# A change to a kernel

A Trainium2 kernel in raw Bass. Each change is traced through the code before it is run; then its result is given, and at the end why.

## The inputs

From the reference program:

~~~python
kernel_name = 'mk_early_fusion_embed_d1_tok_img256_r4_35f27a'
~~~

The reference program's inputs, by name, type and shape:

~~~text
x: float32 [8, 64, 64, 3]
x_txt: int32 [8, 512]
fside_BS_continuous_positions: float32 [8, 512]
L0_tok_fc0_w: float32 [3, 64]
L0_tok_fc0_b: float32 [64]
L0_tok_w1r: float32 [4, 64, 64, 16, 16]
L0_tok_w1i: float32 [4, 64, 64, 16, 16]
L0_tok_w2r: float32 [4, 64, 64, 16, 16]
L0_tok_w2i: float32 [4, 64, 64, 16, 16]
L0_tok_pw_w: float32 [4, 64, 64]
L0_tok_pw_b: float32 [4, 64]
L0_tok_gamma: float32 [4, 64]
L0_tok_beta: float32 [4, 64]
L0_tok_fc1_w: float32 [64, 128]
L0_tok_fc1_b: float32 [128]
L0_tok_fc2_w: float32 [128, 1]
L0_tok_fc2_b: float32 [1]
L0_txt_emb: float32 [64, 64]
L0_txt_locality_shapes: float32 [64, 4]
L0_txt_w1: float32 [128, 64, 7]
L0_txt_b1: float32 [128]
L0_txt_w2: float32 [64, 128, 5]
L0_txt_b2: float32 [64]
L0_txt_w3: float32 [1, 64, 3]
L0_txt_b3: float32 [1]
L0_txt_multiscale_widths: float32 [4]
L0_txt_scale_weights: float32 [4]
L0_attn_A_diag: float32 [64]
L0_attn_G_diag: float32 [64]
L0_attn_dt: float32 [64]
L0_attn_Bmat: float32 [64, 64, 2]
L0_attn_Cmat: float32 [64, 64, 2]
L0_attn_D: float32 [64]
L0_ffn_router_w1: float32 [64, 32]
L0_ffn_router_b1: float32 [32]
L0_ffn_router_w2: float32 [32, 6]
L0_ffn_router_b2: float32 [6]
L0_ffn_expert_w1: float32 [6, 64, 64]
L0_ffn_expert_b1: float32 [6, 64]
L0_ffn_expert_w2: float32 [6, 64, 64]
L0_ffn_expert_b2: float32 [6, 64]
L0_ffn_expert_w3: float32 [6, 64, 64]
L0_ffn_expert_b3: float32 [6, 64]
~~~

## The kernel

This version passes the check below. Parts that the changes do not touch are left out, as marked.

~~~python
from contextlib import ExitStack
import concourse.bass as bass
from concourse import mybir
import numpy as np
F32 = mybir.dt.float32
I32 = mybir.dt.int32
ALU = mybir.AluOpType
ACT = mybir.ActivationFunctionType
AX_X = mybir.AxisListType.X
P = 128
B, BP = 8, 4
X = Y = 64
C = D = 64
LAYERS = 4
KX, KY = 32, 16
PX = X * Y
NPAIR = X // 2
S = 512
ST = S // P
SCALES = 4
L = X + S
TILES = B * L // P
TT = B * ST
T = 16
CH = S // T
E, EP = 6, 3
EPS = 1e-5
TWO_PI_IN = 2 * np.pi * (1 - 2.0 ** -21)
NS = 8
NW = 8
WC = KX * C // 2
TILES_OF_CONSTANTS = {
# ... lines 33 to 39 left out
AT, WIDTH = {}, {}
# ... lines 41 to 46 left out
UNITS = 16
AT_STEP = {}
# ... lines 49 to 53 left out
    for _u in range(6):
        AT_STEP["out", 5 * _u + _k] = (10 + _u, _part)
AT_STEP["out", 31] = (UNITS, "p")
STEPS = KY + 2
FORWARD_X = [(2, 3), (4, 5), (6, 7), (8, 9), (10, 11), (12,), (13,), (14,), (15,)] + [()] * (STEPS - 9)
INVERSE_X = [()] * 9 + [(0, 1), (2, 3), (4, 5), (6, 7), (8, 9), (10, 11), (12, 13), (), (14, 15)]
READ_Z = [(), (0,), (1,), (2,), (3,)] + [()] * 5 + [(4, 5), (6, 7), (8, 9), (10, 11), (12, 13), (14,), (15,), ()]
ODD_POWERS = [(3, 1), (5, 3), (9, 4), (13, 3)]
POWER_ROUNDS = 8 + len(ODD_POWERS)
SCAN_AT = 23
GA = 8
def build_program(nc, xs, toks, pos, cmain, ctext, ctail, lconst, wspec, out):
    nc.disable_value_cache = True
    with ExitStack() as ctx:
        def sb(name, shape, dt=F32):
            return ctx.enter_context(nc.sbuf_tensor(name, shape, dt))
        def sem(name):
            return ctx.enter_context(nc.semaphore(name))
        hbuf = sb("hbuf", [P, BP, PX])
        abuf = sb("abuf", [P, 16, B * C])
        big = sb("big", [P, NW * WC + NS * 512])
        stage = sb("stage", [P, 6 * 512])
        tok = sb("tok", [P, TILES, D])
        amps = sb("amps", [P, TT, D])
        tv = sb("tv", [P, 12, TT])
# ... lines 79 to 90 left out
        banks = [ctx.enter_context(nc.psum_tensor(f"bank{i}", [P, 512], F32)) for i in range(8)]
        zdram = nc.dram_tensor("zdram", (KY, 8, 4, 16, 64), F32).ap()
        wring = big[:, 0:NW * WC].rearrange("p (n w) -> p n w", w=WC)
        spec = big[:, NW * WC:NW * WC + NS * 512].rearrange("p (s k b) -> p s k b", s=NS, b=B)
        af = [stage[:, 512 * i:512 * (i + 1)] for i in range(4)]
        zs = [stage[:, 512 * i:512 * (i + 1)] for i in range(2)]
        z2 = [stage[64 * (i % 2):64 * (i % 2) + 64, 512 * (2 + i // 2):512 * (3 + i // 2)] for i in range(4)]
        NY = 2
        ys = [stage[:, 512 * (4 + i):512 * (5 + i)] for i in range(NY)]
        OB = (4, 5, 6, 0, 1, 2)
        NO = len(OB)
        ab1 = abuf[:, :, :].rearrange("p a n -> p (a n)")
        hb1 = hbuf[:, :, :].rearrange("p a n -> p (a n)")
        sp1 = big[:, :]
        csts = {"main": cst, "text": ab1[:, 4608:4608 + WIDTH["text"]], "tail": ab1[:, 5632:5632 + WIDTH["tail"]]}
        def c(name, rows=slice(0, P), lo=0, n=None):
            tile, a, b = AT[name]
            return csts[tile][rows, a + lo:(b if n is None else a + lo + n)]
        xt = [big[:, NW * WC + 512 * i:NW * WC + 512 * (i + 1)] for i in range(4)]
        XB = (0, 1, 4, 5)
        const_in = sem("const_in")
        toks_in = sem("toks_in"); onehot = sem("onehot"); pad0 = sem("pad0")
        conv1_mm = sem("conv1_mm"); conv1_act = sem("conv1_act"); conv2_mm = sem("conv2_mm")
        conv2_act = sem("conv2_act"); ctx_mm = sem("ctx_mm"); emb_mm = sem("emb_mm"); emb_out = sem("emb_out")
        tvec = sem("tvec"); tact = sem("tact")
        tail_in = sem("tail_in"); text_in = sem("text_in")
        pos_in = sem("pos_in"); xd_ready = sem("xd_ready"); r_done = sem("r_done"); squared = sem("squared")
        exp_done = sem("exp_done"); sin_done = sem("sin_done"); product = sem("product"); e_free = sem("e_free")
        summed = sem("summed"); field_mm = sem("field_mm"); field_sb = sem("field_sb"); field_tr = sem("field_tr")
        field_out = sem("field_out"); vch = sem("vch"); dstep = sem("dstep"); pstep = sem("pstep")
        x_in = sem("x_in"); fc0_mm = sem("fc0_mm"); h_ready = sem("h_ready"); lc_in = sem("lc_in")
        w_in = [sem(f"w_in{i}") for i in range(NW)]
        t_mm = sem("t_mm"); xt_dve = sem("xt_dve"); xt_act = sem("xt_act"); f1_mm = sem("f1_mm"); af_dve = sem("af_dve"); af_act = sem("af_act")
        a_in = [sem(f"a_in{i}") for i in range(4)]
        f2_mm = sem("f2_mm"); s_act = sem("s_act"); s_dve = sem("s_dve"); mix_mm = sem("mix_mm")
        zs_ready = sem("zs_ready"); z_out = [sem(f"z_out{i}") for i in range(4)]
        z_in = [sem(f"z_in{i}") for i in range(4)]
        i1_mm = sem("i1_mm"); inverse_in = sem("inverse_in"); ys_ready = sem("ys_ready"); y_in = [sem(f"y_in{i}") for i in range(NY)]
        o_mm = sem("o_mm"); o_stats = sem("o_stats"); o_act = sem("o_act"); bn_dve = sem("bn_dve")
        bn_mm = sem("bn_mm"); bn_act = sem("bn_act")
        fc1_mm = sem("fc1_mm"); fc1_act = sem("fc1_act"); fc2_mm = sem("fc2_mm"); fc0_act = sem("fc0_act"); bn_rs = sem("bn_rs"); ft_ready = sem("ft_ready")
        img_in = sem("img_in")
        ln_dve = sem("ln_dve"); ln_act = sem("ln_act"); tp_mm = sem("tp_mm"); tp_out = sem("tp_out")
# ... lines 134 to 143 left out
        stored = sem("stored")
# ... lines 145 to 148 left out
        embt = sp1[:, 8192:8192 + TT * 68].rearrange("p (t e) -> p t e", e=68)
        xin = [sp1[0:6, PX * i:PX * (i + 1)] for i in range(2)]
        eb3, rb3 = (x[:, :, :].rearrange("p a n -> p (a n)").rearrange("p (t d) -> p t d", d=D) for x in (eb, rb))
        NH = 8
# ... lines 153 to 162 left out
        ph = ab1[:, 4608:4608 + 4 * P].rearrange("p (k n) -> p k n", n=P)
# ... lines 164 to 167 left out
        def power(e):
            return pm[:, 2 ** e - 1, :] if e <= 4 else ph[:, e - 5, :]
# ... lines 170 to 182 left out
        NM = EP * TILES // 4
# ... lines 184 to 187 left out
        w1t = tok
        def bc(v, n):
            return v.unsqueeze(2).to_broadcast([P, v.shape[1], n])
        def spectrum_parts(ky):
            src = banks[4 + ky % 2][:, :].rearrange("p (b k) -> p b k", b=BP)
            for part in range(2):
                for b2 in range(2):
                    yield (spec[64 * part:64 * part + 64, ky % NS, :, b2::2].rearrange("p k b -> p b k"),
                           src[64 * b2:64 * b2 + 64, :, 64 * part:64 * part + 64])
        def spectrum_room(eng, l, ky):
            eng.wait_ge(f2_mm, 16 * l + ky + 1)
            if ky >= NS:
                eng.wait_ge(mix_mm, 32 * l + NW + 2 * (ky - NS + 1))
        def rows_done(eng, l, g):
            eng.wait_ge(xt_dve, (GA + 16) * l + (2 * g + 2 if g < GA else GA + g + 1))
            if g >= GA:
                eng.wait_ge(xt_act, (16 - GA) * l + g - GA + 1)
        def y_done(eng, l, g):
            if g < GA:
                eng.wait_ge(af_dve, GA * l + g + 1)
            else:
                eng.wait_ge(af_act, (16 - GA) * l + g - GA + 1)
        def spectrum_done(eng, l, n):
            eng.wait_ge(s_dve, 8 * l + (n + 1) // 2)
            if n > 1:
                eng.wait_ge(s_act, 8 * l + n // 2)
        block = ctx.enter_context(nc.Block())
        @block.sync
        def _(sp):
            sp.dma_start(csts["text"], ctext).then_inc(text_in, 16)
            for b in range(B):
                if b >= 2:
                    sp.wait_ge(onehot, b - 1)
                sp.dma_start(toki[:, 512 * (b % 2):512 * (b % 2 + 1)], toks[b:b + 1, :].to_broadcast([P, S])
                             ).then_inc(toks_in, 16)
                sp.wait_ge(toks_in, 16 * (b + 1))
                if b in (0, 1, 3, 5):
                    bp = (b + 1) // 2
                    if bp >= 2:
                        sp.wait_ge(fc0_mm, 8 * (bp - 1))
                    sp.dma_start(xin[bp % 2], xs[bp]).then_inc(x_in, 16)
                    sp.wait_ge(x_in, 16 * (bp + 1))
            sp.dma_start(cst[:, :], cmain).then_inc(const_in, 16)
            with sp.Fori(0, LAYERS) as l:
                def weights(n):
                    used = sp.snap(32 * l + n + 1)
                    if n == 0:
                        moved = sp.snap(l + 1)
                        sp.wait_ge(inverse_in, moved)
                    sp.wait_ge(mix_mm, used)
                    sp.wait_ge(const_in, 16)
                    sp.dma_start(wring[:, n % NW, :], wspec[bass.ds(2 * KY * l + n, 1)].rearrange("l p n -> (l p) n")
                                 ).then_inc(w_in[n % NW], 16)
                def positions(i):
                    sp.dma_start(posb[:, :], pos[bass.ds(2 * l + i, 1), :].to_broadcast([P, S])).then_inc(pos_in, 16)
                for n in range(NW):
                    weights(n)
                started = sp.snap(16 * l + 1)
                halfway = sp.snap(8 * l + ST)
                sp.wait_ge(h_ready, started)
                sp.wait_ge(const_in, 16)
                positions(0)
                for g in range(16):
                    y_done(sp, l, g)
                    sp.dma_start(abuf[g::16, :, :].rearrange("p a n -> p (a n)"), af[g % 4]).then_inc(a_in[g % 4], 16)
                def z_read(ky):
                    stored, used = sp.snap(64 * (4 * l + ky // 4 + 1)), sp.snap(16 * l + ky - 3)
                    sp.wait_ge(z_out[ky % 4], stored)
                    if ky >= 4:
                        sp.wait_ge(i1_mm, used)
                    sp.dma_start(z2[ky % 4], zdram[ky].rearrange("k q (r b) o -> (k q r) (b o)", r=2)
                                 ).then_inc(z_in[ky % 4], 16)
                for step in range(STEPS):
                    if step < KY:
                        filled = sp.snap(16 * l + step + 1)
                        sp.wait_ge(zs_ready, filled)
                        for q in range(4):
                            sp.dma_start(zdram[step, :, q].rearrange("k m o -> m k o"),
# ... lines 266 to 271 left out
                    if step == 8:
                        sp.wait_ge(xd_ready, halfway)
                        sp.wait_ge(const_in, 16)
                        positions(1)
            sp.wait_ge(o_mm, 32 * LAYERS)
# ... lines 277 to 281 left out
            for b in range(B):
                sp.wait_ge(res, b + 1)
                sp.dma_start(out[b, X:L, :].rearrange("(t p) d -> p t d", p=P),
                             w1t[:, ST * b:ST * (b + 1), :]).then_inc(stored, 16)
            sp.wait_ge(res, B + 1)
            for b in range(B):
                sp.dma_start(out[b, 0:X, :], w1t[64 * (b % 2):64 * (b % 2) + 64, TT + b // 2, :]).then_inc(stored, 16)
            sp.wait_ge(stored, 32 * B)
        @block.gpsimd
        def _(pool):
            for i in range(2):
                nc.gpsimd.memset(oh[i], 0.0)
                nc.gpsimd.memset(g1[i], 0.0)
                nc.gpsimd.memset(g2[i], 0.0).then_inc(pad0, 1)
            nc.gpsimd.memset(ampr[:, 0, :], 0.0).then_inc(e_free, 1)
            nc.gpsimd.memset(ampr[:, 1, :], 0.0).then_inc(summed, 1)
            nc.gpsimd.memset(basis[:, :], 0.0).then_inc(field_mm, 1)
            nc.gpsimd.memset(fieldt[:, :], 0.0).then_inc(inverse_in, 1)
            pool.wait_ge(tvec, 1)
            G = nc.gpsimd.tensor_tensor
            with pool.Fori(0, LAYERS) as l:
                def unit_sum(m):
                    e, t = eb[:, m % 2, :], m // 2
                    pool.wait_ge(product, 16 * l + m + 1)
                    if m % 2 == 0:
                        pool.wait_ge(field_mm, 8 * l + t + 1)
                        G(basis[:, :], e[:, 0:S], e[:, S:2 * S], ALU.add).then_inc(e_free, 1)
                        nc.gpsimd.tensor_copy(ampr[:, t % 2, :], amps[:, bass.ds(8 * l + t, 1), :].rearrange("p a d -> p (a d)")
                                              ).then_inc(pstep, 1)
                    else:
                        G(e[:, 0:S], e[:, 0:S], e[:, S:2 * S], ALU.add).then_inc(pstep, 1)
                        pool.wait_ge(pstep, 16 * l + 2 * t + 2)
                        G(basis[:, :], basis[:, :], e[:, 0:S], ALU.add).then_inc(summed, 1)
                for m in range(UNITS):
                    if m == 4:
                        pool.wait_ge(h_ready, 16 * l + 16)
                        pool.dma_start(lcst[:, :], lconst[bass.ds(l, 1)].rearrange("l p n -> (l p) n")).then_inc(lc_in, 16)
                    unit_sum(m)
            for k, (w, u, t, n) in enumerate(((w1_t, un_t, tok[:, 0:TT, :], TT), (w1_i, un_i, tok[:, TT:TILES, :], TILES - TT))):
                pool.wait_ge(ln_dve, 2 * (k + 1))
                G(w, u, c("dvec").unsqueeze(1).to_broadcast([P, n, D]), ALU.mult).then_inc(pch, 1)
                pool.wait_ge(pch, k + 1)
                G(w, w, t, ALU.add).then_inc(skip, 1)
            for n in range(9):
                pool.wait_ge(gated, 4 * (n + 1))
                G(prod[n % 2][:, :, 1:4, :], prod[n % 2][:, :, 1:4, :], prod[n % 2][:, :, 4:7, :], ALU.add).then_inc(halved, 1)
        @block.vector
        def _(dve):
            links = [0]
            def link(ins):
                links[0] += 1
                ins.then_inc(vch, 1)
                dve.wait_ge(vch, links[0])
            V = nc.vector
            dve.wait_ge(text_in, 16)
            dve.wait_ge(pad0, 2)
            for b in range(B):
                i = b % 2
                dve.wait_ge(toks_in, 16 * (b + 1))
                if b >= 2:
                    dve.wait_ge(conv1_mm, b - 1)
                    dve.wait_ge(emb_mm, b - 1)
                t = toki[:, 512 * i:512 * (i + 1)]
                V.tensor_scalar(oh[i][0:64, 3:3 + S], t[0:64, :], c("vocab", slice(0, 64)), None, ALU.is_equal)
                V.tensor_scalar(oh[i][64:128, 2:2 + S], t[64:128, :], c("vocab", slice(64, 128)), None,
                                ALU.is_equal).then_inc(onehot, 1)
                if b >= 1:
                    dve.wait_ge(emb_mm, b)
                    V.tensor_copy(embt[:, ST * (b - 1):ST * b, :],
                                  banks[6][:, 0:ST * 68].rearrange("p (t e) -> p t e", e=68)).then_inc(emb_out, 1)
            dve.wait_ge(emb_mm, B)
            V.tensor_copy(embt[:, ST * (B - 1):ST * B, :],
                          banks[6][:, 0:ST * 68].rearrange("p (t e) -> p t e", e=68)).then_inc(emb_out, 1)
            dve.wait_ge(emb_out, B)
            lp = [embt[:, :, 64 + k] for k in range(4)]
            cen, ph, absw, amp, cxs = tv[:, 0], tv[:, 1], tv[:, 2], tv[:, 3], tv[:, 4]
            rw = [tv[:, 5 + s] for s in range(SCALES)]
            sw2 = tv[:, 10, 0:SCALES]
            link(V.tensor_scalar(tv[:, 9], lp[0], 0.05, None, ALU.mult))
            link(V.tensor_tensor(cen.rearrange("p (b t) -> p b t", t=ST), tv[:, 9].rearrange("p (b t) -> p b t", t=ST),
                                 c("bytepos").unsqueeze(1).to_broadcast([P, B, ST]), ALU.add))
            link(V.tensor_scalar(ph, lp[3], 0.5, 0.25, ALU.mult, ALU.add))
            link(V.tensor_scalar(tv[:, 9], lp[1], -1.0, None, ALU.mult))
            link(V.tensor_tensor(absw, lp[1], tv[:, 9], ALU.max))
            for s in range(SCALES):
                link(V.tensor_scalar(rw[s], absw, c("widths", lo=s, n=1), EPS, ALU.mult, ALU.add))
                link(V.reciprocal(rw[s], rw[s]))
            link(V.tensor_tensor(sw2, c("swts"), c("swts"), ALU.mult))
            dve.wait_ge(tact, 2)
            link(V.tensor_tensor(amp, cxs, tv[:, 11], ALU.mult))
            link(V.tensor_tensor(amps[:, :, :], embt[:, :, 0:D], bc(amp, D), ALU.mult))
            V.tensor_copy(tv[:, 9], amp).then_inc(tvec, 1)
            agd = c("agd")
            o = lambda i: co[:, i:i + 1]
            dve.wait_ge(tact, 3)
            dts = o(0)
            link(V.tensor_tensor(o(1), dts, agd[:, 0:1], ALU.mult))
            link(V.tensor_tensor(o(2), agd[:, 1:2], o(1), ALU.subtract))
            link(V.tensor_scalar(o(2), o(2), 0.0, None, ALU.max))
            link(V.tensor_tensor(o(3), o(1), o(2), ALU.add))
            link(V.tensor_tensor(o(4), o(3), o(3), ALU.mult))
# ... lines 383 to 390 left out
            link(V.memset(co[:, 10:14], 1.0))
            lo, hi = slice(0, 64), slice(64, 128)
            for col, top, bot in ((10, 8, 9), (11, 0, None), (12, 8, 0), (13, 9, None)):
                link(V.tensor_copy(co[lo, col:col + 1], co[lo, top:top + 1]))
                if bot is not None:
                    link(V.tensor_copy(co[hi, col:col + 1], co[hi, bot:bot + 1]))
            CHAINED = 32
            def basis_part(l, stage_name, step, chained):
                m, part = AT_STEP.get((stage_name, step), (0, ""))
                t, e, r = m // 2, eb[:, m % 2, :], rb[:, m % 2, :]
                def chain(ins):
                    chained[0] += 1
                    ins.then_inc(dstep, 1)
                    dve.wait_ge(dstep, CHAINED * l + chained[0])
                def of_byte(v):
                    return v[:, bass.ds(8 * l + t, 1)]
                if part == "u" and m % 2 == 0:
                    if m % 8 == 0:
                        dve.wait_ge(pos_in, 32 * l + 16 * (t // ST) + 16)
                    if m:
                        dve.wait_ge(squared, 16 * l + m)
                    V.tensor_scalar(xd[:, :], posb[:, :], of_byte(cen), None, ALU.subtract).then_inc(xd_ready, 1)
                    dve.wait_ge(xd_ready, 8 * l + t + 1)
                if "u" in part:
                    if m >= 2:
                        dve.wait_ge(product, 16 * l + m - 1)
                    for k in range(2):
                        ins = V.tensor_scalar(r[:, S * k:S * (k + 1)], xd[:, :], of_byte(rw[2 * (m % 2) + k]), of_byte(ph),
                                              ALU.mult, ALU.add)
                    chain(ins)
                if "r" in part:
                    chain(V.tensor_copy(kb[:, :].bitcast(I32), r))
                    V.tensor_tensor(r, r, kb[:, :].bitcast(I32), ALU.subtract).then_inc(r_done, 1)
                if "p" in part and m:
                    e, r = eb[:, (m - 1) % 2, :], rb[:, (m - 1) % 2, :]
                    dve.wait_ge(exp_done, 16 * l + m)
                    dve.wait_ge(sin_done, 16 * l + m)
                    for k in range(2):
                        s = 2 * ((m - 1) % 2) + k
                        ins = V.scalar_tensor_tensor(out=e[:, S * k:S * (k + 1)], in0=e[:, S * k:S * (k + 1)],
                                                     scalar=sw2[:, s:s + 1], in1=r[:, S * k:S * (k + 1)],
                                                     op0=ALU.mult, op1=ALU.mult)
                    ins.then_inc(product, 1)
# ... lines 434 to 447 left out
                def spectrum(ky):
                    spectrum_room(dve, l, ky)
                    for dst, src in spectrum_parts(ky):
                        ins = V.tensor_copy(dst, src)
                    ins.then_inc(s_dve, 1)
# ... lines 453 to 496 left out
            def power_round(i):
                dve.wait_ge(pw_mm, i)
                if i <= 8:
                    if i < 8:
                        V.tensor_copy(qm[i], banks[7][:, P:2 * P])
                    V.tensor_copy(power(i), banks[7][:, 0:P]).then_inc(pw_out, 1)
                else:
                    k, n = ODD_POWERS[i - 9]
                    V.tensor_copy(pm[:, k - 1:k - 1 + n, :], banks[7][:, 0:P * n].rearrange("p (k n) -> p k n", n=P)
                                  ).then_inc(pw_out, 1)
            im = c("cmat", lo=64, n=64)
            link(V.tensor_scalar(im, im, -1.0, None, ALU.mult))
            def layer_norm(src, dst, tmp, tiles, k):
                v = lambda i: lnv[:, i, tiles]
                link(V.reduce_sum(v(0), src, AX_X))
                link(V.tensor_scalar(v(1), v(0), 1.0 / D, None, ALU.mult))
                link(V.tensor_tensor(dst, src, bc(v(1), D), ALU.subtract))
                link(V.tensor_tensor(tmp, dst, dst, ALU.mult))
                link(V.reduce_sum(v(2), tmp, AX_X))
                V.tensor_scalar(v(3), v(2), 1.0 / D, EPS, ALU.mult, ALU.add).then_inc(ln_dve, 1)
                dve.wait_ge(ln_act, k)
                link(V.reciprocal(v(5), v(4)))
                V.tensor_tensor(dst, dst, bc(v(5), D), ALU.mult).then_inc(ln_dve, 1)
# ... lines 520 to 527 left out
            def image_tokens(half):
                dve.wait_ge(fc2_mm, 8 * (half + 1))
                for q in range(4):
                    r = slice(32 * q, 32 * q + 8)
                    ins = V.tensor_scalar(ft[half][r, :], banks[4 + half][r, :], c("fc2_b", r), None, ALU.add)
                ins.then_inc(ft_ready, 1)
            def step(j):
                dve.wait_ge(st_mm, j)
                V.tensor_tensor(sx4[:, :, :, j], banks[6][:, :].rearrange("p (g c) -> p g c", c=CH), sx4[:, :, :, j],
                                ALU.add).then_inc(st_out, 1)
            def span(i):
                if i == 0:
                    dve.wait_ge(st_out, T - 1)
                    V.tensor_copy(ends, sx4[:, :, :, T - 1]).then_inc(ke_out, 1)
                d = 2 ** i
                dve.wait_ge(ke_mm, i + 1)
                V.tensor_tensor(ends[:, :, d:CH], banks[7][:, 0:16 * (CH - d)].rearrange("p (g c) -> p g c", g=16),
                                ends[:, :, d:CH], ALU.add).then_inc(ke_out, 1)
# ... lines 546 to 602 left out
            link(V.tensor_reduce(mx, lg, axis=AX_X, op=ALU.max))
            V.tensor_tensor(lg, lg, bc(mx, E), ALU.subtract).then_inc(gate, 1)
            dve.wait_ge(gate_act, 1)
            link(V.reduce_sum(sm, pr, AX_X))
# ... lines 607 to 629 left out
            V.memset(gates[:, :, 0], 1.0)
            V.tensor_tensor(gates[:, :, 1:E + 1], gv[:, 0], gv[:, 3], ALU.add).then_inc(gate, 1)
            dve.wait_ge(gate, 3)
            for g in range(9):
                dve.wait_ge(gt_mm, g + 1)
                V.tensor_copy(gtt[:, 512 * g:512 * (g + 1)], banks[7 - g % 2][0:E, :]).then_inc(gt_out, 1)
            for n in range(10):
                if n < 9:
                    for t in range(4):
# ... lines 639 to 642 left out
                        V.tensor_tensor(prod[n % 2][:, t], banks[4 + t][:, 0:(E + 1) * D].rearrange("p (e d) -> p e d", d=D),
                                        gates[:, i, :].unsqueeze(2).to_broadcast([P, E + 1, D]), ALU.mult).then_inc(gated, 1)
                if n:
                    w = w1[:, 4 * n - 4:4 * n, :]
# ... lines 647 to 649 left out
                    dve.wait_ge(reduced, n)
                    V.tensor_tensor(w1t[:, 4 * n - 4:4 * n, :], w, h2[:, 4 * n - 4:4 * n, :], ALU.add).then_inc(res, 1)
        @block.scalar
        def _(act):
            A = nc.scalar.activation
            act.wait_ge(text_in, 16)
            act.wait_ge(pad0, 2)
            def lift(n):
                xg, bp = n % 8, n // 8
                act.wait_ge(fc0_mm, n + 1)
                A(hbuf[:, bp, 512 * xg:512 * (xg + 1)], banks[4 + n % 2][:, :], ACT.Identity,
                  bias=c("fc0_b")).then_inc(fc0_act, 1)
            for q in range(BP):
# ... lines 663 to 674 left out
                    lift(n)
            act.wait_ge(ctx_mm, BP)
            act.wait_ge(emb_out, B)
            A(tv[:, 4].rearrange("p (q i s) -> p q i s", q=BP, i=2),
              banks[7][:, 0:TT].rearrange("p (q s i) -> p q i s", q=BP, i=2), ACT.Sigmoid, bias=c("cb3")).then_inc(tact, 1)
            A(tv[:, 11], embt[:, :, 66], ACT.Sigmoid).then_inc(tact, 1)
            A(tv[:, 10, 8:9], c("agd", lo=2, n=1), ACT.Sigmoid).then_inc(tact, 1)
            act.wait_ge(fc0_act, 32)
            nc.scalar.copy(bn[:, 14:15], c("fc0_b")).then_inc(h_ready, 16)
            nc.scalar.copy(bn[:, 15:16], c("fc0_b")).then_inc(mix_mm, NW)
            def basis_part(l, stage_name, step):
                m, part = AT_STEP.get((stage_name, step), (0, ""))
                if part == "s":
                    if m % 2 == 0:
                        act.wait_ge(xd_ready, 8 * l + m // 2 + 1)
                        act.wait_ge(e_free, 8 * l + m // 2 + 1)
                    else:
                        act.wait_ge(summed, 8 * l + m // 2 + 1)
                    for k in range(2):
                        ins = A(eb[:, m % 2, S * k:S * (k + 1)], xd[:, :], ACT.Square,
                                scale=tv[:, 5 + 2 * (m % 2) + k, bass.ds(8 * l + m // 2, 1)])
                    ins.then_inc(squared, 1)
                if part == "p" and m < UNITS:
                    for f in (("exp", "sin"), ("sin", "exp"))[m % 2]:
                        if f == "exp":
                            act.wait_ge(squared, 16 * l + m + 1)
                            A(eb[:, m % 2, :], eb[:, m % 2, :], ACT.Exp, scale=-0.5).then_inc(exp_done, 1)
                        else:
                            act.wait_ge(r_done, 16 * l + m + 1)
                            A(rb[:, m % 2, :], rb[:, m % 2, :], ACT.Sin, scale=TWO_PI_IN).then_inc(sin_done, 1)
            def field_down(l, i):
                act.wait_ge(field_mm, 8 * l + 4 * i + 5)
                A(fieldt[:, :], banks[7][0:64, :], ACT.Copy).then_inc(field_sb, 1)
            def field_tokens(l, i):
                act.wait_ge(field_tr, 2 * l + i + 1)
                A(tok[:, bass.ds(8 * l + 4 * i, ST), :], banks[7][:, 0:ST * D].rearrange("p (t d) -> p t d", d=D),
                  ACT.Copy).then_inc(field_out, 1)
            with act.Fori(0, LAYERS) as l:
# ... lines 713 to 722 left out
                def spectrum(ky):
                    spectrum_room(act, l, ky)
                    for dst, src in spectrum_parts(ky):
                        ins = A(dst, src, ACT.Copy)
                    ins.then_inc(s_act, 1)
                def y_move(ky):
                    act.wait_ge(ys_ready, 16 * l + ky + 1)
                    act.dma_start(abuf[ky::16, :, :].rearrange("p a n -> p (a n)"), ys[ky % NY]).then_inc(y_in[ky % NY], 16)
                spectrum(1)
                for step in range(STEPS):
# ... lines 733 to 736 left out
                    for ky in INVERSE_X[step]:
                        act.wait_ge(i1_mm, 16 * l + ky + 1)
                        if ky >= NY:
                            act.wait_ge(y_in[ky % NY], 16 * (KY // NY * l + ky // NY))
# ... lines 741 to 760 left out
                for g in range(16):
                    px = hbuf[:, :, 256 * g:256 * (g + 1)]
                    A(px, px, ACT.Gelu, scale=bn[:, 11:12], bias=bn[:, 13:14]).then_inc(h_ready, 1)
                    if g == 2:
                        field_tokens(l, 1)
# ... lines 766 to 790 left out
            for m in range(NM + 1):
                if m < NM:
                    act.wait_ge(e1_mm, m + 1)
                    if m >= 4:
                        act.wait_ge(e2_mm, m - 3)
                    A(hr[m % 4], banks[m % 2][:, :], ACT.Relu, bias=c("eb1", lo=m % EP, n=1)).then_inc(e1_act, 1)
                if m:
                    act.wait_ge(e2_mm, m)
                    A(ha[:, 512 * (m - 1):512 * m], banks[2 + (m - 1) % 2][:, :], ACT.Relu,
                      bias=c("eb2", lo=(m - 1) % EP, n=1)).then_inc(e2_act, 1)
                if m == 1:
                    act.wait_ge(gate, 1)
# ... lines 803 to 807 left out
        def _(pe):
            mm, tr = nc.tensor.matmul, nc.tensor.transpose
            pe.wait_ge(text_in, 16)
            def lift(n):
                xg, bp = n % 8, n // 8
                if xg == 0:
                    pe.wait_ge(x_in, 16 * (bp + 1))
                if n >= 2:
                    pe.wait_ge(fc0_act, n - 1)
                mm(banks[4 + n % 2][:, :], c("fc0", slice(0, 6)), xin[bp % 2][:, 512 * xg:512 * (xg + 1)],
                   start=True, stop=True).then_inc(fc0_mm, 1)
            for q in range(BP):
                for i in range(2):
                    b = 2 * q + i
                    pe.wait_ge(onehot, b + 1)
                    if q:
                        pe.wait_ge(conv1_act, b - 1)
# ... lines 825 to 828 left out
                    if b >= 1:
                        pe.wait_ge(emb_out, b)
                    for st in range(ST):
                        ins = mm(banks[6][:, 68 * st:68 * (st + 1)], oh[i][0:64, 3 + P * st:3 + P * (st + 1)],
                                 c("emb", slice(0, 64)), start=True, stop=True)
                    ins.then_inc(emb_mm, 1)
                for n in range(8 * q, 8 * q + 4):
                    lift(n)
# ... lines 837 to 852 left out
                ins.then_inc(ctx_mm, 1)
            pe.wait_ge(const_in, 16)
            def field(l, t):
                pe.wait_ge(summed, 8 * l + t + 2)
                if t == ST:
                    pe.wait_ge(field_out, 2 * l + 1)
                mm(banks[7][0:D, :], ampr[:, t % 2, :], basis[:, :], start=(t % ST == 0), stop=(t % ST == ST - 1)
                   ).then_inc(field_mm, 1)
            def field_transpose(l, i):
                pe.wait_ge(field_sb, 2 * l + i + 1)
                for pt in range(ST):
                    ins = mm(banks[7][:, D * pt:D * (pt + 1)], fieldt[:, P * pt:P * (pt + 1)], c("ident", slice(0, D), n=D),
                             start=True, stop=True)
                ins.then_inc(field_tr, 1)
            def basis_part(l, stage_name, step):
                m, part = AT_STEP.get((stage_name, step), (0, ""))
                if "p" in part and m < UNITS and m % 2 and m >= 3:
                    field(l, (m - 3) // 2)
            with pe.Fori(0, LAYERS) as l:
                def to_rows(xp):
                    if xp % 2 == 0:
                        pe.wait_ge(h_ready, 16 * l + xp // 2 + 1)
                    if xp >= 4 and xp % 2 == 0:
                        rows_done(pe, l, xp // 2 - 2)
                    for bp in range(BP):
                        ins = tr(banks[XB[xp % 4]][:, P * bp:P * (bp + 1)], hbuf[:, bp, P * xp:P * (xp + 1)], c("ident"))
                    ins.then_inc(t_mm, 1)
# ... lines 880 to 895 left out
                def forward_x(ky):
                    if ky >= 2:
                        spectrum_done(pe, l, ky - 1)
                    for bp in range(BP):
                        ins = mm(banks[4 + ky % 2][:, P * bp:P * (bp + 1)], abuf[:, ky, P * bp:P * (bp + 1)],
                                 c("dft_x"), start=True, stop=True)
                    ins.then_inc(f2_mm, 1)
                def inverse_x(pair):
                    for ky in pair:
                        pe.wait_ge(z_in[ky % 4], 16 * (4 * l + ky // 4 + 1))
                    lo = 512 * (2 + pair[0] // 2 % 2)
                    for ky in pair:
                        if ky >= 2:
                            pe.wait_ge(ys_ready, 16 * l + ky - 1)
                        mm(banks[2 + ky % 2][:, :], c("idft_x", lo=P * (ky % 2), n=P), stage[:, lo:lo + 512],
                           start=True, stop=True).then_inc(i1_mm, 1)
                def pointwise(q):
                    xg, bp = q // BP, q % BP
                    mm(banks[OB[q % NO]][:, :], lcst[:, 0:P], hbuf[:, bp, 512 * xg:512 * (xg + 1)], start=True, stop=False)
                forward_x(0)
                forward_x(1)
                for ky in range(STEPS):
                    for nxt in FORWARD_X[ky]:
                        forward_x(nxt)
                    if ky < KY:
# ... lines 921 to 923 left out
                        for half in range(2):
                            n = 2 * ky + half
                            pe.wait_ge(w_in[n % NW], 16 * (2 * KY // NW * l + n // NW + 1))
                            for k in range(4 * half, 4 * half + 4):
                                for q in range(4):
# ... lines 929 to 935 left out
                    if ky >= KY:
                        if ky == KY:
                            pe.wait_ge(lc_in, 16 * (l + 1))
                            pe.wait_ge(zs_ready, 16 * (l + 1))
                        for q in range(2 * (ky - KY), 2 * (ky - KY) + 2):
# ... lines 941 to 1017 left out
            def head2(k):
                half, xg = k // 8, k % 8
                pe.wait_ge(fc1_act, 4 * k + 4)
                for q in range(4):
                    ins = mm(banks[4 + half][32 * q:32 * q + 8, :], c("fc2", lo=7 - xg, n=8), hid[(4 * k + q) % NH],
                             start=(xg == 0), stop=(xg == 7))
                ins.then_inc(fc2_mm, 1)
# ... lines 1025 to 1083 left out
            def cols(n):
                return u2t[:, 512 * n:512 * (n + 1)]
# ... lines 1086 to 1096 left out
            def gates_to_rows():
                pe.wait_ge(gate, 3)
                for g in range(9):
                    if g >= 2:
                        pe.wait_ge(gt_out, g - 1)
                    for k in range(4):
                        ins = tr(banks[7 - g % 2][0:E, P * k:P * (k + 1)], gates[:, 4 * g + k, 1:E + 1], c("ident"))
                    ins.then_inc(gt_mm, 1)
                pe.wait_ge(gt_out, 9)
            def outputs(n):
                for t in range(4):
                    if n:
                        pe.wait_ge(gated, 4 * (n - 1) + t + 1)
                    for k in range(EP):
                        m = EP * n + k
                        mm(banks[4 + t][:, D + P * k:D + P * (k + 1)], ha[:, 512 * m + P * t:512 * m + P * (t + 1)],
                           c("ew3", lo=P * k, n=P), start=True, stop=True)
                    mm(banks[4 + t][:, 0:D], gtt[:, 512 * n + P * t:512 * n + P * (t + 1)],
                       c("eb3", slice(64, 70)), start=True, stop=True).then_inc(e3_mm, 1)
# ... lines 1116 to 1137 left out
    ky = np.arange(KY)
# ... lines 1139 to 1161 left out
def kernel(**inputs):
# ... lines 1163 to 1171 left out
    def put(name, v, row=0, col=0):
        v = v.reshape(v.shape[0], -1)
        tile, lo, _ = AT[name]
        lo += col
        csts[tile][row:row + v.shape[0], lo:lo + v.shape[1]] = v
    dft_y, dft_x, idft_x, idft_y = spectra()
# ... lines 1178 to 1204 left out
    put("cb1", tx["b1"][:, None]); put("cb2", np.tile(tx["b2"][:, None], (2, 1)))
# ... lines 1206 to 1214 left out
    put("rw1", ff["router_w1"]); put("rb1", np.tile(ff["router_b1"][:, None], (4, 1)))
# ... lines 1216 to 1228 left out
    xs = a["x"].reshape(BP, 2, PX, 3).transpose(0, 1, 3, 2).reshape(BP, 6, PX)
# ... lines 1230 to 1233 left out
    args = [nc.dram_tensor(k, v.shape, mybir.dt.from_np(v.dtype), kind="ExternalInput").ap() for k, v in arrays.items()]
    out = nc.dram_tensor("out", (B, L, D), F32, kind="ExternalOutput").ap()
# ... lines 1236 to 1239 left out
~~~

## The check

Each version is built for the chip and then run in the instruction-level simulator with its race detector on. The run must end, and the outputs must be finite and agree with the reference within bounds. A version can fail by a data race, a semaphore race, a deadlock, NaN or inf, wrong values, a read of memory that it has not written, or a refusal by the build. The simulator fills memory that was never written with NaN and refuses most reads of bytes that still belong to an earlier tile.

## Change 1, to the kernel above

~~~diff
--- before.py
+++ after.py
@@ -57,7 +57,7 @@
 STEPS = KY + 2
 FORWARD_X = [(2, 3), (4, 5), (6, 7), (8, 9), (10, 11), (12,), (13,), (14,), (15,)] + [()] * (STEPS - 9)
 INVERSE_X = [()] * 9 + [(0, 1), (2, 3), (4, 5), (6, 7), (8, 9), (10, 11), (12, 13), (), (14, 15)]
-READ_Z = [(), (0,), (1,), (2,), (3,)] + [()] * 5 + [(4, 5), (6, 7), (8, 9), (10, 11), (12, 13), (14,), (15,), ()]
+READ_Z = [(), (0,), (1,), (2,), (3,), (), (), (), (), (4, 5), (6, 7), (8, 9), (10, 11), (12,), (13,), (14,), (15,), ()]
 ODD_POWERS = [(3, 1), (5, 3), (9, 4), (13, 3)]
 POWER_ROUNDS = 8 + len(ODD_POWERS)
 SCAN_AT = 23
@@ -94,7 +94,8 @@
         spec = big[:, NW * WC:NW * WC + NS * 512].rearrange("p (s k b) -> p s k b", s=NS, b=B)
         af = [stage[:, 512 * i:512 * (i + 1)] for i in range(4)]
         zs = [stage[:, 512 * i:512 * (i + 1)] for i in range(2)]
-        z2 = [stage[64 * (i % 2):64 * (i % 2) + 64, 512 * (2 + i // 2):512 * (3 + i // 2)] for i in range(4)]
+        z2 = [stage[:, 512 * (2 + i):512 * (3 + i)] for i in range(2)]
+        z2 += [big[:, NW * WC + 512 * i:NW * WC + 512 * (i + 1)] for i in range(6)]
         NY = 2
         ys = [stage[:, 512 * (4 + i):512 * (5 + i)] for i in range(NY)]
         OB = (4, 5, 6, 0, 1, 2)
@@ -109,7 +110,7 @@
         xt = [big[:, NW * WC + 512 * i:NW * WC + 512 * (i + 1)] for i in range(4)]
         XB = (0, 1, 4, 5)
         const_in = sem("const_in")
-        toks_in = sem("toks_in"); onehot = sem("onehot"); pad0 = sem("pad0")
+        toks_in = [sem(f"toks_in{i}") for i in range(2)]; onehot = sem("onehot"); pad0 = sem("pad0")
         conv1_mm = sem("conv1_mm"); conv1_act = sem("conv1_act"); conv2_mm = sem("conv2_mm")
         conv2_act = sem("conv2_act"); ctx_mm = sem("ctx_mm"); emb_mm = sem("emb_mm"); emb_out = sem("emb_out")
         tvec = sem("tvec"); tact = sem("tact")
@@ -118,13 +119,13 @@
         exp_done = sem("exp_done"); sin_done = sem("sin_done"); product = sem("product"); e_free = sem("e_free")
         summed = sem("summed"); field_mm = sem("field_mm"); field_sb = sem("field_sb"); field_tr = sem("field_tr")
         field_out = sem("field_out"); vch = sem("vch"); dstep = sem("dstep"); pstep = sem("pstep")
-        x_in = sem("x_in"); fc0_mm = sem("fc0_mm"); h_ready = sem("h_ready"); lc_in = sem("lc_in")
+        x_in = [sem(f"x_in{i}") for i in range(2)]; fc0_mm = sem("fc0_mm"); h_ready = sem("h_ready"); lc_in = sem("lc_in")
         w_in = [sem(f"w_in{i}") for i in range(NW)]
         t_mm = sem("t_mm"); xt_dve = sem("xt_dve"); xt_act = sem("xt_act"); f1_mm = sem("f1_mm"); af_dve = sem("af_dve"); af_act = sem("af_act")
         a_in = [sem(f"a_in{i}") for i in range(4)]
         f2_mm = sem("f2_mm"); s_act = sem("s_act"); s_dve = sem("s_dve"); mix_mm = sem("mix_mm")
         zs_ready = sem("zs_ready"); z_out = [sem(f"z_out{i}") for i in range(4)]
-        z_in = [sem(f"z_in{i}") for i in range(4)]
+        z_in = [sem(f"z_in{i}") for i in range(8)]
         i1_mm = sem("i1_mm"); inverse_in = sem("inverse_in"); ys_ready = sem("ys_ready"); y_in = [sem(f"y_in{i}") for i in range(NY)]
         o_mm = sem("o_mm"); o_stats = sem("o_stats"); o_act = sem("o_act"); bn_dve = sem("bn_dve")
         bn_mm = sem("bn_mm"); bn_act = sem("bn_act")
@@ -215,18 +216,25 @@
         @block.sync
         def _(sp):
             sp.dma_start(csts["text"], ctext).then_inc(text_in, 16)
-            for b in range(B):
+            def ids(b):
                 if b >= 2:
                     sp.wait_ge(onehot, b - 1)
                 sp.dma_start(toki[:, 512 * (b % 2):512 * (b % 2 + 1)], toks[b:b + 1, :].to_broadcast([P, S])
-                             ).then_inc(toks_in, 16)
-                sp.wait_ge(toks_in, 16 * (b + 1))
-                if b in (0, 1, 3, 5):
-                    bp = (b + 1) // 2
-                    if bp >= 2:
-                        sp.wait_ge(fc0_mm, 8 * (bp - 1))
-                    sp.dma_start(xin[bp % 2], xs[bp]).then_inc(x_in, 16)
-                    sp.wait_ge(x_in, 16 * (bp + 1))
+                             ).then_inc(toks_in[b % 2], 16)
+            def image(bp):
+                if bp >= 2:
+                    sp.wait_ge(fc0_mm, 8 * (bp - 1))
+                sp.dma_start(xin[bp % 2], xs[bp]).then_inc(x_in[bp % 2], 16)
+            ids(0)
+            ids(1)
+            image(0)
+            image(1)
+            for b in range(2, 6):
+                ids(b)
+            image(2)
+            ids(6)
+            ids(7)
+            image(3)
             sp.dma_start(cst[:, :], cmain).then_inc(const_in, 16)
             with sp.Fori(0, LAYERS) as l:
                 def weights(n):
@@ -251,12 +259,11 @@
                     y_done(sp, l, g)
                     sp.dma_start(abuf[g::16, :, :].rearrange("p a n -> p (a n)"), af[g % 4]).then_inc(a_in[g % 4], 16)
                 def z_read(ky):
-                    stored, used = sp.snap(64 * (4 * l + ky // 4 + 1)), sp.snap(16 * l + ky - 3)
+                    stored = sp.snap(64 * (4 * l + ky // 4 + 1))
                     sp.wait_ge(z_out[ky % 4], stored)
-                    if ky >= 4:
-                        sp.wait_ge(i1_mm, used)
-                    sp.dma_start(z2[ky % 4], zdram[ky].rearrange("k q (r b) o -> (k q r) (b o)", r=2)
-                                 ).then_inc(z_in[ky % 4], 16)
+                    sp.wait_ge(const_in, 16)
+                    sp.dma_start(z2[ky // 2][64 * (ky % 2):64 * (ky % 2) + 64, :],
+                                 zdram[ky].rearrange("k q (r b) o -> (k q r) (b o)", r=2)).then_inc(z_in[ky % 8], 16)
                 for step in range(STEPS):
                     if step < KY:
                         filled = sp.snap(16 * l + step + 1)
@@ -335,9 +342,9 @@
             V = nc.vector
             dve.wait_ge(text_in, 16)
             dve.wait_ge(pad0, 2)
-            for b in range(B):
+            def one_hots(b):
                 i = b % 2
-                dve.wait_ge(toks_in, 16 * (b + 1))
+                dve.wait_ge(toks_in[i], 16 * (b // 2 + 1))
                 if b >= 2:
                     dve.wait_ge(conv1_mm, b - 1)
                     dve.wait_ge(emb_mm, b - 1)
@@ -349,31 +356,11 @@
                     dve.wait_ge(emb_mm, b)
                     V.tensor_copy(embt[:, ST * (b - 1):ST * b, :],
                                   banks[6][:, 0:ST * 68].rearrange("p (t e) -> p t e", e=68)).then_inc(emb_out, 1)
-            dve.wait_ge(emb_mm, B)
-            V.tensor_copy(embt[:, ST * (B - 1):ST * B, :],
-                          banks[6][:, 0:ST * 68].rearrange("p (t e) -> p t e", e=68)).then_inc(emb_out, 1)
-            dve.wait_ge(emb_out, B)
-            lp = [embt[:, :, 64 + k] for k in range(4)]
-            cen, ph, absw, amp, cxs = tv[:, 0], tv[:, 1], tv[:, 2], tv[:, 3], tv[:, 4]
-            rw = [tv[:, 5 + s] for s in range(SCALES)]
-            sw2 = tv[:, 10, 0:SCALES]
-            link(V.tensor_scalar(tv[:, 9], lp[0], 0.05, None, ALU.mult))
-            link(V.tensor_tensor(cen.rearrange("p (b t) -> p b t", t=ST), tv[:, 9].rearrange("p (b t) -> p b t", t=ST),
-                                 c("bytepos").unsqueeze(1).to_broadcast([P, B, ST]), ALU.add))
-            link(V.tensor_scalar(ph, lp[3], 0.5, 0.25, ALU.mult, ALU.add))
-            link(V.tensor_scalar(tv[:, 9], lp[1], -1.0, None, ALU.mult))
-            link(V.tensor_tensor(absw, lp[1], tv[:, 9], ALU.max))
-            for s in range(SCALES):
-                link(V.tensor_scalar(rw[s], absw, c("widths", lo=s, n=1), EPS, ALU.mult, ALU.add))
-                link(V.reciprocal(rw[s], rw[s]))
-            link(V.tensor_tensor(sw2, c("swts"), c("swts"), ALU.mult))
-            dve.wait_ge(tact, 2)
-            link(V.tensor_tensor(amp, cxs, tv[:, 11], ALU.mult))
-            link(V.tensor_tensor(amps[:, :, :], embt[:, :, 0:D], bc(amp, D), ALU.mult))
-            V.tensor_copy(tv[:, 9], amp).then_inc(tvec, 1)
+            one_hots(0)
+            one_hots(1)
             agd = c("agd")
             o = lambda i: co[:, i:i + 1]
-            dve.wait_ge(tact, 3)
+            dve.wait_ge(tact, 1)
             dts = o(0)
             link(V.tensor_tensor(o(1), dts, agd[:, 0:1], ALU.mult))
             link(V.tensor_tensor(o(2), agd[:, 1:2], o(1), ALU.subtract))
@@ -394,6 +381,30 @@
                 link(V.tensor_copy(co[lo, col:col + 1], co[lo, top:top + 1]))
                 if bot is not None:
                     link(V.tensor_copy(co[hi, col:col + 1], co[hi, bot:bot + 1]))
+            for b in range(2, B):
+                one_hots(b)
+            dve.wait_ge(emb_mm, B)
+            V.tensor_copy(embt[:, ST * (B - 1):ST * B, :],
+                          banks[6][:, 0:ST * 68].rearrange("p (t e) -> p t e", e=68)).then_inc(emb_out, 1)
+            dve.wait_ge(emb_out, B)
+            lp = [embt[:, :, 64 + k] for k in range(4)]
+            cen, ph, absw, amp, cxs = tv[:, 0], tv[:, 1], tv[:, 2], tv[:, 3], tv[:, 4]
+            rw = [tv[:, 5 + s] for s in range(SCALES)]
+            sw2 = tv[:, 10, 0:SCALES]
+            link(V.tensor_scalar(tv[:, 9], lp[0], 0.05, None, ALU.mult))
+            link(V.tensor_tensor(cen.rearrange("p (b t) -> p b t", t=ST), tv[:, 9].rearrange("p (b t) -> p b t", t=ST),
+                                 c("bytepos").unsqueeze(1).to_broadcast([P, B, ST]), ALU.add))
+            link(V.tensor_scalar(ph, lp[3], 0.5, 0.25, ALU.mult, ALU.add))
+            link(V.tensor_scalar(tv[:, 9], lp[1], -1.0, None, ALU.mult))
+            link(V.tensor_tensor(absw, lp[1], tv[:, 9], ALU.max))
+            for s in range(SCALES):
+                link(V.tensor_scalar(rw[s], absw, c("widths", lo=s, n=1), EPS, ALU.mult, ALU.add))
+                link(V.reciprocal(rw[s], rw[s]))
+            link(V.tensor_tensor(sw2, c("swts"), c("swts"), ALU.mult))
+            dve.wait_ge(tact, 3)
+            link(V.tensor_tensor(amp, cxs, tv[:, 11], ALU.mult))
+            link(V.tensor_tensor(amps[:, :, :], embt[:, :, 0:D], bc(amp, D), ALU.mult))
+            V.tensor_copy(tv[:, 9], amp).then_inc(tvec, 1)
             CHAINED = 32
             def basis_part(l, stage_name, step, chained):
                 m, part = AT_STEP.get((stage_name, step), (0, ""))
@@ -653,6 +664,7 @@
         def _(act):
             A = nc.scalar.activation
             act.wait_ge(text_in, 16)
+            A(tv[:, 10, 8:9], c("agd", lo=2, n=1), ACT.Sigmoid).then_inc(tact, 1)
             act.wait_ge(pad0, 2)
             def lift(n):
                 xg, bp = n % 8, n // 8
@@ -678,7 +690,6 @@
             A(tv[:, 4].rearrange("p (q i s) -> p q i s", q=BP, i=2),
               banks[7][:, 0:TT].rearrange("p (q s i) -> p q i s", q=BP, i=2), ACT.Sigmoid, bias=c("cb3")).then_inc(tact, 1)
             A(tv[:, 11], embt[:, :, 66], ACT.Sigmoid).then_inc(tact, 1)
-            A(tv[:, 10, 8:9], c("agd", lo=2, n=1), ACT.Sigmoid).then_inc(tact, 1)
             act.wait_ge(fc0_act, 32)
             nc.scalar.copy(bn[:, 14:15], c("fc0_b")).then_inc(h_ready, 16)
             nc.scalar.copy(bn[:, 15:16], c("fc0_b")).then_inc(mix_mm, NW)
@@ -811,7 +822,7 @@
             def lift(n):
                 xg, bp = n % 8, n // 8
                 if xg == 0:
-                    pe.wait_ge(x_in, 16 * (bp + 1))
+                    pe.wait_ge(x_in[bp % 2], 16 * (bp // 2 + 1))
                 if n >= 2:
                     pe.wait_ge(fc0_act, n - 1)
                 mm(banks[4 + n % 2][:, :], c("fc0", slice(0, 6)), xin[bp % 2][:, 512 * xg:512 * (xg + 1)],
@@ -902,12 +913,11 @@
                     ins.then_inc(f2_mm, 1)
                 def inverse_x(pair):
                     for ky in pair:
-                        pe.wait_ge(z_in[ky % 4], 16 * (4 * l + ky // 4 + 1))
-                    lo = 512 * (2 + pair[0] // 2 % 2)
+                        pe.wait_ge(z_in[ky % 8], 16 * (2 * l + ky // 8 + 1))
                     for ky in pair:
                         if ky >= 2:
                             pe.wait_ge(ys_ready, 16 * l + ky - 1)
-                        mm(banks[2 + ky % 2][:, :], c("idft_x", lo=P * (ky % 2), n=P), stage[:, lo:lo + 512],
+                        mm(banks[2 + ky % 2][:, :], c("idft_x", lo=P * (ky % 2), n=P), z2[ky // 2],
                            start=True, stop=True).then_inc(i1_mm, 1)
                 def pointwise(q):
                     xg, bp = q // BP, q % BP
~~~

### Trace

1. Hunks in order.
- `READ_Z`: pairs (4,5) to (10,11) move one step earlier, to steps 9 to 12. 12 goes to step 13, 13 stays at 14, 14 at 15, 15 at 16.
- `z2`: eight full-height tiles: two in `stage` (1024:2048), six in `big` at `NW * WC + 512 * i`.
- `toks_in`, `x_in`: two semaphores each; `z_in`: eight.
- Sync queue prologue: `ids`, `image` replace the loop; completion waits go.
- `z_read`: `i1_mm` wait removed, `const_in` wait added, new destination and semaphore.
- - Vector prologue: `one_hots(0)`, `one_hots(1)`, the `co` chain, `one_hots(2..7)`, then the `tv` chain; `tact` thresholds change.
- Scalar: the `agd` sigmoid moves first.
- PE: `x_in[bp % 2]`, `z_in[ky % 8]`, moving operand `z2[ky // 2]`.

2. `READ_Z` length. Entries 0 to 4, four empties at 5 to 8, then nine entries at 9 to 17: 18 = `STEPS`. Each of 0..15 appears once. Every read is at or after its store step: 11 is stored at step 11 and read at 12; 12 is read at 13, 15 at 16. No read precedes the store that its `z_out` wait needs.

3. Layout. `spec` has 64*8 = 512 elements per slot from 8192, so `z2[2+i]` is exactly spec slot i, i = 0..5. Ky 4,5 go to slot 0; 6,7 to 1; 8,9 to 2; 10,11 to 3; 12,13 to 4; 14,15 to 5. `xt` is also slots 0..3, and `embt` (8192 to 10368) covers slots 0..4. `stage` tiles keep exactly the old bytes for ky 0..3. Rows `64 * (ky % 2)` put the pair in one 128-row tile, which matches the old pairing used with `idft_x`. The matmul has 128 rows in each operand, 512 columns, one bank: legal.

4. Does the DMA overwrite a spectrum not yet mixed? Slot 0 last holds ky 8. At step 9 the sync queue first waits `zs_ready` >= 16l+10, which follows the mix of ky 9; matmuls complete in program order, so the mix of ky 8 is finished. Slot 1 (ky 9): step 10, value 16l+11. Slot 2 (ky 10): step 11. Slot 3 (ky 11): step 12, 16l+13. Slot 4 (ky 12): step 13, 16l+14. Slot 5 (ky 13): step 15, 16l+16. Each has at least one mix of margin. Slots 6 and 7, which ky 14 and 15 still need, are untouched. The spectrum copies into slots 0..5 precede those mixes through `spectrum_done` in the forward path. The mix itself is partly left out, but `spectrum_room` confirms its slot use by `ky % NS`.

5. Who overwrites `z2[2..7]` next? Next layer, `xt` is filled after `t_mm`, whose transposes come after the last `inverse_x` (14,15) on PE, so `t_mm` implies those reads are complete. Slots 4 and 5 are refilled by the spectra of ky 4 and 5, behind `f2_mm`. After layer 3 the sync queue waits `o_mm` >= 128. Scratch writes to this area in the left-out lines 453 to 496 and 741 to 760 cannot be checked.

6. Removed `i1_mm` wait: it protected z2 reuse within a layer. Each pair now has its own tile, so nothing within a layer reuses one. It also ordered semaphore counts; that is the next check.

7. `z_in[ky % 8]`: two increments of 16 per layer, threshold 16*(2l + ky//8 + 1): layer 0 gives 16, 32; layer 1 gives 48, 64; layer 3 gives 112, 128. Could ky+8's DMA increment before PE has waited for ky? Ky 8 and 9 are issued at step 11, behind `zs_ready` 16l+12, so PE has mixed 11 and already waited for 0,1 at step 9. Ky 10, 11 at step 12: PE waited for 2,3 at step 10. Ky 12 at step 13, behind mix 13: PE waited for 4,5 at step 11. Ky 13 at step 14. Ky 14 at step 15 behind mix 15: 6,7 were waited for at step 12. Ky 15 likewise. Next layer's ky 0 is behind next layer's mixes. Two DMAs in flight never share one semaphore, the danger that the Trainium skill's DMA page describes.

8. `z_out`: at step 9 the wait for ky 4 is 64*(4l+2), while ky 8's stores on `z_out[0]` are already issued. Can those fill the count? `zs` has two buffers, so ky 6 cannot be written until ky 4's stores have drained; that wait lies in left-out lines, but the reuse needs it and the former step 10 read was equally after ky 8's stores. The move by one step adds no new in-flight pair: for ky 5, ky 9's stores at step 9 precede its wait in both orders. For ky 10 the next user of `z_out[2]` is ky 14, later than step 12.

9. Progress of the z pipeline. PE step 11 needs reads of sync step 9; 13 needs step 11; 14 needs 12; 15 needs step 14 (`zs_ready` 16l+15), as before; 17 needs 16. No read became later than before, and one backward wait is gone. `const_in` stays at 16 for good, so the added wait never blocks after the load.

10. Token ids. Slot 0: ids(0), then ids(2) after `onehot` >= 1. Vector waits `toks_in[0]` >= 16, 32, 48, 64 for b = 0, 2, 4, 6; slot 1 is alike. `onehot` >= 1 means both slot-0 reads (the first completes ahead of the incrementing one) and the wait for 16 are past. ids(7) waits `onehot` >= 6, after b = 5. Closed for both race kinds.

11. Images. image(2) waits `fc0_mm` >= 8, image(3) >= 16, so xin reads are finished and PE's wait for 16 on that `x_in` is past. PE thresholds: bp 0 and 1 need 16, bp 2 and 3 need 32. Removed final `x_in` wait: `weights` overwrites xin only after `mix_mm` gets NW from the scalar copy behind `fc0_act` >= 32, which PE reached after waiting on every image. Closed.

12. Prologue deadlock? image(2) blocks the queue until lift 7, in PE round q = 0; this needs ids 0,1 and image 0, all issued. ids(6) needs one_hots(4), which needs ids(4), issued before. image(3) needs lift 15 from q = 1, with one-hots 2,3 and image 1. ids(5) needs `onehot` 4. No cycle.

13. Vector reordering. `tact` >= 1 is met by the first sigmoid, which needs only `text_in`; that wait stands above it. It writes `tv[:, 10, 8:9]`, read as `dts`, with `sw2` in columns 0..3 apart. `agd` was already read from the text constants with no wait for the main ones. The amplitude product waits `tact` >= 3, now after the other two sigmoids; these need `emb_out` 8 and `ctx_mm`, and neither needs anything that Vector does after it blocks. `link` counts in emission order, so the reorder stays consistent. The eight lines inside the `co` chain are left out; no further `tact` increment is visible.

14. Names: `cen`, `ph`, `rw`, `sw2` are still bound before `basis_part` runs. `embt` is read by the `tv` chain before the loop, each read inside a `link`, which waits on `vch` for it to complete. The change adds six semaphores.

15. Weighing. No fault appears. The riskiest new access is the z read into spec slots still cycling; `sp.wait_ge(zs_ready, filled)` ahead of each read closes it, and PE order with `t_mm` closes the next layer. The residue is possible scratch use of that area in unseen lines. The forecast is a pass.

Verdict before the run: it passes the check (chance of passing: 85 in 100).

### Result

The version passed the check.

## Why change 1 passed

A near version failed with a semaphore race:

~~~text
SemaphoreRace: SP (I-842) increments semaphore 164:z_in0 from 32 to 48 and is not ordered after PE (I-10148)'s wait for it >= 32, which can be met by SP (I-728) (incremented it to 32) and also by this update: on hardware the wait may pass after either.
~~~

From that version to this one:

~~~diff
--- before.py
+++ after.py
@@ -126,5 +126,5 @@
         f2_mm = sem("f2_mm"); s_act = sem("s_act"); s_dve = sem("s_dve"); mix_mm = sem("mix_mm")
         zs_ready = sem("zs_ready"); z_out = [sem(f"z_out{i}") for i in range(4)]
-        z_in = [sem(f"z_in{i}") for i in range(4)]
+        z_in = [sem(f"z_in{i}") for i in range(8)]
         i1_mm = sem("i1_mm"); inverse_in = sem("inverse_in"); ys_ready = sem("ys_ready"); y_in = [sem(f"y_in{i}") for i in range(NY)]
         o_mm = sem("o_mm"); o_stats = sem("o_stats"); o_act = sem("o_act"); bn_dve = sem("bn_dve")
@@ -264,5 +264,5 @@
                     sp.wait_ge(const_in, 16)
                     sp.dma_start(z2[ky // 2][64 * (ky % 2):64 * (ky % 2) + 64, :],
-                                 zdram[ky].rearrange("k q (r b) o -> (k q r) (b o)", r=2)).then_inc(z_in[ky % 4], 16)
+                                 zdram[ky].rearrange("k q (r b) o -> (k q r) (b o)", r=2)).then_inc(z_in[ky % 8], 16)
                 for step in range(STEPS):
                     if step < KY:
@@ -914,5 +914,5 @@
                 def inverse_x(pair):
                     for ky in pair:
-                        pe.wait_ge(z_in[ky % 4], 16 * (4 * l + ky // 4 + 1))
+                        pe.wait_ge(z_in[ky % 8], 16 * (2 * l + ky // 8 + 1))
                     for ky in pair:
                         if ky >= 2:
~~~

The easiest place to break was the deletion of `sp.wait_ge(i1_mm, used)` from `z_read`. For ky 8 that wait demanded 16l+5, the inverse matmul of ky 4, which PE issues after its wait for ky 4's read. It therefore protected the semaphore count as well as the z2 tile.

The near version had the new tiles but kept `z_in[ky % 4]`. On `z_in0`, layer 0, ky 0 makes 16, ky 4 makes 32 and ky 8 makes 48. PE waits for 32 in `inverse_x` of (4, 5), at step 11. The queue issues ky 8 also at step 11, behind `zs_ready` 12, which likely shows only the mix of ky 11 finished. The message reports exactly 32 to 48 unordered after the wait for 32. An increment ordered after those that the wait counted would also be safe, but nothing orders ky 8's after ky 4's.

`z_in[ky % 8]` with `16 * (2 * l + ky // 8 + 1)` puts ky 8 behind ky 0 instead, for which PE waited at step 9. The other pairs hold too: ky 10 issues at step 12 against a wait at 10, ky 12 at 13 against 11, ky 13 at 14 against 11, ky 14 at 15 against 12. The data is kept safe separately: each slot of `spec` is overwritten only after a `zs_ready` count past its last mix.

On a chip. No chip run of this version is shown, and a pass in the simulator leaves that open.

The trace in hindsight. The forecast was right. Step 7 decided it: it asked whether ky+8 could increment before PE's wait for ky, and its thresholds 16, 32, then 48, 64, and 112, 128 recount correctly. Step 6 had already seen that the removed wait ordered counts. The final weighing ranks the slot overwrite as riskiest, while the near version's fault was the count closed in step 7. Step 8 rests partly on the left-out store lines, step 4 on the left-out mix, step 5 on left-out scratch writes, and step 12 on the left-out place of lifts 4 to 7. The pass settles these doubts for the simulator only.

To carry over. When a change gives DMA destinations more buffers and drops the reuse wait, check whether that wait also kept the next increment of each shared semaphore behind the consumer's earlier wait, or behind the increments which that wait counted; recount the issue step against the wait step for every pair.
